# A change to a kernel

A Trainium2 kernel in raw Bass. Each change is traced through the code before it is run; then its result is given, and at the end why.

## The inputs

The reference program's inputs, by name, type and shape:

~~~text
x: float32 [12500, 128]
src: int32 [212500]
dst: int32 [212500]
edge_type_16: int32 [212500]
L0_gnn_weight: float32 [8, 128, 128]
L0_gnn_w_comp: float32 [16, 8]
L0_gnn_h_bias: float32 [128]
L1_gnn_W_neigh: float32 [128, 128]
L1_gnn_W_self: float32 [128, 128]
L1_gnn_b_self: float32 [128]
~~~

## The kernel

This version passes the check below. Parts that the changes do not touch are left out, as marked.

~~~python
import concourse.bass as bass
from concourse import mybir
from contextlib import ExitStack
import math
F32 = mybir.dt.float32
I32 = mybir.dt.int32
ALU = mybir.AluOpType
ACT = mybir.ActivationFunctionType
AX = mybir.AxisListType.X
BF16 = mybir.dt.bfloat16
DVE_ONLY = [mybir.EngineType.DVE]
P = 128
WIN = 16
CPG = 8
UNROLL = 8
SLOTS = 8
AHEAD = 8
WIDE_SLOTS = 4
TPH = 4
QUAD = TPH * P
# ... lines 21 to 27 stand in the diff
EPS = 1e-5
def gnn_kernel(nc, x_in, src, dst, etype, weight, w_comp, h_bias, w_neigh, w_self, b_self, x1_rows, out):
    n_nodes, d = x_in.shape
    (n_edges,) = src.shape
# ... lines 32 to 37 left out
    etiles = -(-n_edges // (P * P))
    chunks = etiles * P
    groups = chunks // CPG
# ... lines 41 to 51 left out
    full_rows = ntiles * P
    nbodies = tiles_p // UNROLL
    assert nodes_p >= n_nodes + WIN and rest_nodes > 0 and tiles_p == TPH * bodies
    last_quad = n_nodes // QUAD
    last_tiles = ntiles - last_quad * TPH
    HALF = UNROLL // 2
    assert full_ntiles == last_quad * TPH + 1
    def done_at(k):
        return groups if k == last_quad else (17 * (k + 1) + 3) // 2
    def front(g):
        return 0 if g < PLAIN else min(FRONT, max(2 * g - 2 - 2 * BEHIND, 0) // 17)
    assert all((max(2 * g - 2 - 2 * BEHIND, 0) * 3856) >> 16 == max(2 * g - 2 - 2 * BEHIND, 0) // 17 for g in range(groups))
# ... lines 64 to 70 stand in the diff
    for q in range(units):
        g0 = (plain_units + q) * UNROLL
        room.append(math.ceil((sum(late_of(g) for g in range(g0, g0 + UNROLL)) + DRIFT) / P))
# ... lines 74 to 79 left out
        before = sum(late_of(g) for g in range(g0, g0 + h))
        after = before + late_of(g0 + h)
# ... lines 82 to 85 left out
    with ctx:
        def sb(name, shape, dt=F32):
            return ctx.enter_context(nc.sbuf_tensor(name, shape, dt))
        def pb(name, shape):
            return ctx.enter_context(nc.psum_tensor(name, shape, F32))
        def sem(name):
            return ctx.enter_context(nc.semaphore(name))
        acc = sb("acc", [P, 2, nodes_p])
        mem = acc[:, :, :].rearrange("p k n -> p (k n)")
# ... lines 95 to 101 left out
        src_t = sb("src_t", [P, chunks + SLOTS * CPG], I32)
        rel_t = sb("rel_t", [P, chunks])
        base = sb("base", [1, chunks], I32)
        span = sb("span", [1, 2], I32)
        ident = sb("ident", [P, P])
        onesm = sb("onesm", [P, P])
        lane_i = sb("lane_i", [P, P], I32)
        lanes = sb("lanes", [P, P])
        lanes_b = sb("lanes_b", [P, P], BF16)
        ones_b = sb("ones_b", [P, P], BF16)
        zeros_b = sb("zeros_b", [P, TPH, widest], BF16)
# ... lines 113 to 117 left out
        thr = sb("thr", [P, etiles + groups])
        padding = sb("padding", [P, etiles])
        expected = sb("expected", [P, etiles])
        lates = sb("lates", [P, etiles])
        lates8 = sb("lates8", [P, etiles])
# ... lines 123 to 128 stand in the diff
        late_b = sb("late_b", [P, UNROLL * CPG], BF16)
        away = sb("away", [P, UNROLL * CPG])
        base_f = sb("base_f", [1, UNROLL * CPG])
        tot_b = sb("tot_b", [UNROLL * CPG, P], BF16)
        dst_1 = sb("dst_1", [P, UNROLL * CPG], I32)
        parts_i = sb("parts_i", [P, TPH, UNROLL * CPG], I32)
# ... lines 135 to 152 left out
        xt = sb("xt", [P, TPH, P])
        rdeg = sb("rdeg", [P, 2, QUAD])
        stats = sb("stats", [P, 2, TPH, 6])
# ... lines 156 to 160 left out
        due = sb("due", [P, etiles])
        late = sb("late", [P, 2])
# ... lines 163 to 170 left out
        work0 = first_layer(chunks).rearrange("p (t e) -> p t e", t=etiles)
# ... lines 172 to 174 left out
        sums = first_layer(2 * CPG * n_bases * WIN)
        zsb = sums.rearrange("p (u c b n) -> p u c b n", u=2, c=CPG, b=n_bases)
        halves = first_layer(2 * 2 * HALF * P)
        eoh = halves[:, 0:2 * HALF * P].rearrange("p (h q e) -> p h q e", h=2, q=HALF)
        erep = halves[:, 2 * HALF * P:2 * 2 * HALF * P].rearrange("p (h q e) -> p h q e", h=2, q=HALF).bitcast(I32)
        wb = first_layer(n_bases * d).rearrange("p (b o) -> p b o", b=n_bases)
        work1 = a.rearrange("p u c b n -> p (u c b n)")[:, 4 * CPG * n_bases * WIN - chunks:4 * CPG * n_bases * WIN].rearrange("p (t e) -> p t e", t=etiles)
        work2 = a.rearrange("p u c b n -> p (u c b n)")[:, 0:chunks].rearrange("p (t e) -> p t e", t=etiles)
        work3 = xt[:, 1, :]
        late_mem = acc[:, 1, 2 * SHIFT:2 * SHIFT + 4 * CPG * REACH]
        oh2 = late_mem.rearrange("p (u c n) -> p u c n", u=4, c=CPG)
        pick_mem = acc[:, 1, 2 * SHIFT + 4 * CPG * REACH:nodes_p].bitcast(BF16)
        to_lane = pick_mem[:, 0:UNROLL * CPG * P].rearrange("p (u c n) -> p u c n", u=UNROLL, c=CPG)
        pick_mem = pick_mem[:, UNROLL * CPG * P:]
        to_col = pick_mem[:, 0:UNROLL * CPG * most].rearrange("p (u x) -> p u x", u=UNROLL)
        pick_mem = pick_mem[:, UNROLL * CPG * most:]
# ... lines 191 to 203 stand in the diff
                  for z in zps]
        lbank = [z[:, 0] for z in zbanks]
        class Sweep:
# ... lines 207 to 223 left out
        class Norm:
            def __init__(self, n):
# ... lines 226 to 232 left out
                self.turned = sem(f"q_turned{n}")
                self.xt_ready = sem(f"q_xt_ready{n}")
                self.product = sem(f"q_product{n}")
                self.deg = sem(f"q_deg{n}")
# ... lines 237 to 239 left out
                self.stats = sem(f"q_stats{n}")
# ... lines 241 to 254 left out
        s_relc = sem("s_relc")
# ... lines 256 to 263 left out
        s_dl = sem("s_dl")
# ... lines 265 to 267 left out
        s_lo = sem("s_lo")
        s_tr = sem("s_tr")
        s_trc = sem("s_trc")
# ... lines 271 to 276 stand in the diff
        quads = [(q, min(TPH, etiles - q)) for q in range(0, etiles, TPH)]
        with nc.Block() as block:
            @block.sync
            def _(sp):
                sp.dma_start(src_i[:, 0, :], src[0:P * P].rearrange("(p e) -> p e", e=P)).then_inc(s_first, 16)
                sp.wait_ge(s_pad, 2)
                for dram, tile, t0 in ((dst, dst_i, 0), (src, src_i, 1)):
# ... lines 284 to 299 left out
            def _(pool):
# ... lines 301 to 305 left out
                nc.gpsimd.memset(ident[:, :], 0.0).then_inc(s_pl, 1)
# ... lines 307 to 310 left out
                nc.gpsimd.memset(src_t[:, chunks:chunks + SLOTS * CPG], 0).then_inc(s_const, 1)
# ... lines 312 to 318 left out
            def _(act):
                act.wait_ge(s_first, 16)
                nc.scalar.copy(work3, src_i[:, 0, :]).then_inc(s_firstf, 1)
                act.wait_ge(s_firstt, 1)
                nc.scalar.copy(idx[:, :, :].rearrange("p s c -> p (s c)"), tps[0][:, 0, 0:SLOTS * CPG]).then_inc(w1.idx_ready, SLOTS)
                act.wait_ge(s_ids, 96)
                nc.scalar.copy(work0, src_i).then_inc(s_srcf, 1)
                act.wait_ge(s_bias, 16)
                parts = [(0, SHIFT, zero), (SHIFT, 2 * SHIFT, bias_col), (2 * SHIFT, nodes_p // 2, zero),
                         (nodes_p // 2, nodes_p, zero)]
                assert len(parts) == len(quads)
                act.wait_ge(s_pad, 3)
                for k, (q, m) in enumerate(quads):
                    act.wait_ge(s_tr, k + 1)
# ... lines 333 to 342 stand in the diff
                nc.vector.memset(src_i[:, etiles - 1, :], 0).then_inc(s_pad, 1)
                nc.vector.memset(zero[:, :], 0.0).then_inc(s_pad, 1)
                nc.vector.memset(onesm[:, :], 1.0)
                nc.vector.memset(epst[:, :], EPS)
# ... lines 347 to 352 stand in the diff
                nc.vector.tensor_scalar(rel_of_p_i[:, :], part_i[:, :], n_rels - 1, None, ALU.bitwise_and).then_inc(s_dl, 1)
                nc.vector.tensor_copy(lanes[:, :], lane_i[:, :]).then_inc(s_dl, 1)
                nc.vector.tensor_copy(part_f[:, 0:1], part_i[:, :]).then_inc(s_dl, 1)
                nc.vector.tensor_scalar(padding[:, :], count_i[:, 0:etiles], float(full_chunks), None,
                                        ALU.is_ge).then_inc(s_dl, 1)
                dve.wait_ge(s_dl, 4)
                nc.vector.tensor_copy(rel_of_p[:, :], rel_of_p_i[:, :])
                nc.vector.tensor_scalar(count_i[:, 0:etiles], count_i[:, 0:etiles], 3, None,
# ... lines 361 to 366 stand in the diff
                                        ALU.add).then_inc(s_dl, 1)
                nc.vector.tensor_scalar(xt[:, 0, :], lanes[:, :], float(P // 2), part_f[:, 1:2], ALU.is_ge,
                                        ALU.is_equal).then_inc(s_dl, 1)
                nc.vector.tensor_scalar(due[:, :], count_i[:, 0:etiles], QUAD / 8.5, -QUAD / 8.5, ALU.mult, ALU.add).then_inc(s_dl, 1)
                dve.wait_ge(s_dl, 10)
                nc.vector.tensor_scalar(count_v[:, :], count_v[:, :], 0.0, 3856.0, ALU.max, ALU.mult).then_inc(s_dl, 1)
                nc.vector.tensor_tensor(tri64[:, :], tri64[:, :], xt[:, 0, :], ALU.mult).then_inc(s_dl, 1)
# ... lines 374 to 376 left out
                nc.vector.tensor_scalar(thr[:, :], count_v[:, :], float(FRONT), float(QUAD), ALU.min,
                                        ALU.mult).then_inc(s_dl, 1)
                dve.wait_ge(s_dl, 14)
# ... lines 380 to 440 stand in the diff
                nc.vector.tensor_tensor(span8, units_in[:, 1, :, 0:UNROLL * CPG - 8],
                                        units_in[:, 1, :, 8:UNROLL * CPG], ALU.subtract).then_inc(s_dl, 1)
                nc.vector.tensor_tensor(gap1, seen[:, 3, 0:P - 1], seen[:, 2, 1:P],
                                        ALU.subtract).then_inc(s_dl, 1)
                nc.vector.tensor_reduce(verdict[0:etiles, 4:5], seen[:, 0, :], AX, ALU.max).then_inc(s_dl, 1)
                nc.vector.tensor_reduce(verdict[0:etiles, 5:6], seen[:, 0, :], AX, ALU.min).then_inc(s_dl, 1)
                dve.wait_ge(s_dl, 40)
                for s in range(1, 9):
                    n = UNROLL * CPG - s
                    nc.vector.tensor_tensor(wide_by[:, s - 1, :, 0:n], units_in[:, 3, :, s:s + n], units_in[:, 2, :, 0:n],
                                            ALU.subtract)
                    last = nc.vector.tensor_tensor(short_of[:, s - 1, :, 0:n], units_in[:, 1, :, 0:n],
                                                   units_in[:, 1, :, s - 1:s - 1 + n], ALU.subtract)
# ... lines 454 to 456 left out
                nc.vector.tensor_reduce(verdict[0:etiles, 3:4], gap1, AX, ALU.max).then_inc(s_dl, 1)
# ... lines 458 to 465 left out
                nc.vector.tensor_reduce(verdict[0:etiles, 7:8], wide_by.rearrange("p s h c -> p (s h c)"), AX,
                                        ALU.max).then_inc(s_dl, 1)
                nc.vector.tensor_scalar(verdict[0:etiles, 4:5], verdict[0:etiles, 4:5], -float(DRIFT), None,
                                        ALU.add).then_inc(s_dl, 1)
                nc.vector.tensor_scalar(verdict[0:etiles, 5:6], verdict[0:etiles, 5:6], -1.0, -float(DRIFT), ALU.mult,
                                        ALU.add).then_inc(s_dl, 1)
                nc.vector.tensor_scalar(verdict[0:etiles, 6:7], verdict[0:etiles, 6:7], float(P), None,
                                        ALU.add).then_inc(s_dl, 1)
                dve.wait_ge(s_dl, 45)
                nc.vector.tensor_scalar(verdict[0:etiles, 7:8], verdict[0:etiles, 7:8], float(P - 1), None,
                                        ALU.add).then_inc(s_dl, 1)
# ... lines 477 to 482 stand in the diff
                    dve.wait_ge(s_rowp, k + 1)
                    nc.vector.tensor_copy(base[0:1, q * P:(q + m) * P].rearrange("p (t e) -> p t e", t=m),
                                          lbank[k % 2][0:1, 0:m, :]).then_inc(s_relc, 1)
                dve.wait_ge(s_relc, 2 * len(quads))
                dve.wait_ge(s_rowp, len(quads) + 1)
                nc.vector.tensor_reduce(flags[0:1, 0:2], lbank[0][0:1, 0:2, :], AX, ALU.max).then_inc(s_dl, 1)
                dve.wait_ge(s_dl, 51)
                nc.vector.tensor_copy(span[0:1, 0:1], flags[0:1, 0:1]).then_inc(s_dl, 1)
                nc.vector.tensor_scalar(flags[0:1, 2:3], flags[0:1, 0:1], float(WIN), None, ALU.is_lt).then_inc(s_dl, 1)
                dve.wait_ge(s_dl, 53)
                nc.vector.scalar_tensor_tensor(out=span[0:1, 1:2], in0=flags[0:1, 1:2], scalar=0.0,
                                               in1=flags[0:1, 2:3], op0=ALU.is_le, op1=ALU.mult).then_inc(s_dl, 1)
# ... lines 495 to 498 left out
            def _(pe):
                pe.wait_ge(s_const, 5)
                pe.wait_ge(s_firstf, 1)
                nc.tensor.transpose(tps[0][:, 0, :], work3, ident[:, :]).then_inc(s_firstt, 1)
# ... lines 503 to 505 left out
                for k, (q, m) in enumerate(quads):
                    if k:
                        pe.wait_ge(s_relc, k)
                    for j in range(m):
                        last = nc.tensor.transpose(tps[1][:, j, :], work2[:, q + j, :], ident[:, :])
                    last.then_inc(s_trr, 1)
                    if k == 0:
# ... lines 513 to 518 stand in the diff
                nc.tensor.matmul(checks[0:etiles, 2, :], lo, ident[:, :], start=True, stop=True)
                nc.tensor.matmul(checks[0:etiles, 3, :], hi, ident[:, :], start=True, stop=True).then_inc(s_chk, 1)
                for k, (q, m) in enumerate(quads):
                    if k >= 2:
                        pe.wait_ge(s_relc, len(quads) + k - 1)
                    for j in range(m):
                        last = nc.tensor.matmul(lbank[k % 2][0:1, j, :], lo[:, q + j:q + j + 1], ident[:, :],
                                                start=True, stop=True)
                    last.then_inc(s_rowp, 1)
                pe.wait_ge(s_relc, 2 * len(quads) - 1)
                pe.wait_ge(s_lo, 3)
                nc.tensor.matmul(lbank[0][0:1, 0, :], wide, ident[:, :], start=True, stop=True)
                nc.tensor.matmul(lbank[0][0:1, 1, :], late[:, 0:1], ident[:, :], start=True, stop=True).then_inc(s_rowp, 1)
                for k, (q, m) in enumerate(quads):
                    if k:
                        pe.wait_ge(s_trc, k)
# ... lines 535 to 540 stand in the diff
        in_order = nc.values_load(span[0:1, 1:2], min_val=0, max_val=1,
                                  skip_runtime_bounds_check_because="a comparison's result")
        def gather_groups(pool, w, table, first=0):
            def body(i, us):
# ... lines 545 to 564 left out
        def stage_first_indices(w):
            for s in range(SLOTS):
                nc.scalar.copy(idx[:, s, :], src_t[:, s * CPG:(s + 1) * CPG]).then_inc(w.idx_ready, 1)
        def stage_indices(w, i, u):
            nc.scalar.copy(idx[:, u % SLOTS, :],
                           src_t[:, bass.ds((i * UNROLL + u + SLOTS) * CPG, CPG)]).then_inc(w.idx_ready, 1)
# ... lines 571 to 576 left out
        def add_group(dve, w, i, u, ready, kinds):
# ... lines 578 to 582 left out
            for c in range(CPG):
# ... lines 584 to 586 left out
                add = nc.vector.tensor_tensor(target, target, yps[u % 2][:, 0:kinds, c, :], ALU.add)
                add.then_inc(w.rmw if c < CPG - 1 else w.group_added, 1)
        def next_sweep(dve, w):
            nc.vector.tensor_scalar(lane[:, :], lane[:, :], float(WIN), None, ALU.add).then_inc(w.moved, 1)
# ... lines 591 to 593 left out
        def load_relations_by_body(sp, w):
# ... lines 595 to 601 left out
            def last_half():
# ... lines 603 to 610 left out
                sp.dma_start(erep[0:part, 1, HALF - 1, :],
                             etype[g0:e0].rearrange("(c e) -> c e", e=P).unsqueeze(1)
                             .to_broadcast([last_group_chunks, n_rels, P])).then_inc(w.relations_in[1], 16)
# ... lines 614 to 624 left out
        def copy_sums(act, w, i, u, indices=True):
            act.wait_ge(w.y_done, i * UNROLL + u + 1)
            act.wait_ge(w.z_done, i * UNROLL + u + 1 + 2)
            nc.scalar.copy(zsb[:, u % 2], zps[u % 2][:, :, :, :]).then_inc(w.z_copied, 1)
            if indices:
                stage_indices(w, i, u)
        def scale_onehot(dve, w, i, u):
            g = i * UNROLL + u
            h = u // HALF
            if u % HALF == 0:
                dve.wait_ge(w.wc_ready, i * 2 + h + 1)
                dve.wait_ge(w.relations_in[h], (i + 1) * 16 * HALF)
                nc.vector.tensor_scalar(eoh[:, h], erep[:, h], rel_of_p[:, 0:1], None,
                                        ALU.is_equal).then_inc(w.eoh_ready, 1)
# ... lines 639 to 776 left out
        n1, n2 = Norm("_o1"), Norm("_o2")
        with nc.If(in_order):
# ... lines 779 to 794 left out
            ruled = sem("ruled")
            step = sem("pick_step")
            loaded1, loaded2 = (n1.loaded, n1.loaded_late), (n2.loaded, n2.loaded_late)
            stored1, stored2 = (n1.stored, n1.stored_late), (n2.stored, n2.stored_late)
            unit_cols = UNROLL * CPG
# ... lines 800 to 824 left out
            turned = {k: banks[bank_of["quad", k]].rearrange("p (t e) -> p t e", t=TPH) for k in range(all_quads)}
# ... lines 826 to 862 left out
            with nc.Block() as block:
# ... lines 864 to 1004 left out
                def _(act):
                    def roots_of(n, k):
                        act.wait_ge(n.stats, k + 1)
# ... lines 1008 to 1019 left out
                    def clear_quad(k):
                        n0 = k * QUAD
                        act.wait_ge(n1.product, k + 1)
                        nc.scalar.copy(mem[:, SHIFT + n0:SHIFT + n0 + QUAD],
                                       zero[:, 0:1].to_broadcast([P, QUAD])).then_inc(n1.zeroed, 1)
                        act.wait_ge(stored1[k % 2], stores(k))
                        nc.scalar.copy(mem[:, 2 * SHIFT + n0:2 * SHIFT + n0 + QUAD],
                                       bias_col[:, 0:1].to_broadcast([P, QUAD])).then_inc(n1.zeroed, 1)
                    for g in range(groups + 6):
                        if g < groups:
                            act.wait_ge(w1.z_done, g + 1)
                            after(act, w1.y_done, g - 1)
                            nc.scalar.copy(zsb[:, g % 2], zps[g % 2][:, :, :, :]).then_inc(w1.z_copied, 1)
# ... lines 1033 to 1039 left out
                    for k in range(all_quads):
                        m = tiles_of(k)
                        act.wait_ge(n2.turned, k + 1)
                        after(act, n2.product, k)
                        nc.scalar.copy(xt[:, 0:m, :], tps[1][:, 0:m, :]).then_inc(n2.xt_ready, 1)
# ... lines 1045 to 1047 left out
                def _(dve):
                    def add_windows(n, k, base_n, sums):
# ... lines 1050 to 1052 left out
                        nc.vector.tensor_tensor(xout[:, k % 2, 0:m], xin[:, k % 2, 0:m], sums[:, 0:m, :],
                                                ALU.add).then_inc(n.added, 1)
                    def quad_stats(n, k):
# ... lines 1056 to 1064 left out
                        last.then_inc(n.stats, 1)
                    def quad_factors(n, k):
# ... lines 1067 to 1070 left out
                        nc.vector.scalar_tensor_tensor(out=shift[:, :], in0=mv[:, :, 0], scalar=-1.0, in1=rstd[:, :],
                                                       op0=ALU.mult, op1=ALU.mult).then_inc(n.factors, 1)
                    def quad_done(k):
                        if k >= 2:
                            dve.wait_ge(stored1[k % 2], stores(k - 2))
                        add_windows(n1, k, 16 * (k // 2 + 1) + (16 if k == last_quad else 0), turned[k])
# ... lines 1077 to 1079 left out
                    def quad_out(k):
                        if k >= 2:
                            dve.wait_ge(stored2[k % 2], 16 * (k // 2))
                        add_windows(n2, k, 32 * (k // 2 + 1) + (16 if k == last_quad else 0), tps[1])
                        quad_stats(n2, k)
                        quad_factors(n2, k)
                    def quad_means(k):
                        m = tiles_of(k)
# ... lines 1088 to 1093 stand in the diff
                    def relations_onehot(m):
                        h = m % 2
                        after(dve, w1.wc_ready, m - 1)
                        dve.wait_ge(w1.relations_in[h], (m // 2 + 1) * 16 * HALF)
                        nc.vector.tensor_scalar(eoh[:, h], erep[:, h], rel_of_p[:, 0:1], None,
                                                ALU.is_equal).then_inc(w1.eoh_ready, 1)
                    def scale(g):
                        m = g // HALF
                        after(dve, rows_read, g - 3)
                        nc.vector.tensor_tensor(
                            oh1[:, g % 4], rel_t[:, g * CPG:(g + 1) * CPG].unsqueeze(2).to_broadcast([P, CPG, WIN]),
                            lane[:, :].unsqueeze(1).to_broadcast([P, CPG, WIN]), ALU.is_equal).then_inc(w1.onehot, 1)
# ... lines 1106 to 1108 left out
                        nc.vector.tensor_tensor(
                            a[:, g % 4], oh1[:, g % 4].unsqueeze(2).to_broadcast([P, CPG, n_bases, WIN]),
                            wcp[:, m % 2, g % HALF, :].rearrange("p (c b) -> p c b", c=CPG).unsqueeze(3)
                            .to_broadcast([P, CPG, n_bases, WIN]), ALU.mult).then_inc(w1.a_ready, 1)
                    def add_sums(g):
# ... lines 1114 to 1119 left out
                        for c in range(CPG):
# ... lines 1121 to 1123 left out
                            add = nc.vector.tensor_tensor(target, target, windows[g][:, first:3, c, :], ALU.add)
                            add.then_inc(w1.rmw if c < CPG - 1 else w1.group_added, 1)
                    half_cols = (groups - PLAIN) * CPG // 2
                    for part in range(2):
                        c0 = PLAIN * CPG + part * half_cols
# ... lines 1129 to 1131 left out
                        nc.vector.tensor_tensor(
# ... lines 1133 to 1135 left out
                            ALU.is_ge).then_inc(marked, 1)
                        dve.wait_ge(marked, 2 * part + 1)
                        nc.vector.scalar_tensor_tensor(out=src_t[:, c0:c0 + half_cols], in0=away_rows,
                                                       scalar=float(full_rows), in1=src_t[:, c0:c0 + half_cols],
                                                       op0=ALU.mult, op1=ALU.add).then_inc(marked, 1)
                    dve.wait_ge(marked, 4)
                    dve.sem_inc(late_seen, 1)
                    nc.vector.memset(mem[:, nodes_p:nodes_p + 2 * SHIFT], 0.0).then_inc(marked, 1)
# ... lines 1144 to 1147 left out
                    for g in range(groups + 4):
# ... lines 1149 to 1152 left out
                        if 2 <= g < groups + 2:
                            add_sums(g - 2)
                        if g in out_at:
# ... lines 1156 to 1162 stand in the diff
                    nc.vector.reciprocal(deg_cols[:, :], deg_cols[:, :]).then_inc(inverse, 1)
                    def late_onehot(j):
                        if j < PLAIN:
                            target = oh1[:, j % 4]
                            rel = rel_t[:, j * CPG:(j + 1) * CPG]
                            wide_by = WIN
                        else:
                            c0 = (j - PLAIN) * CPG
                            dve.wait_ge(picked, in_unit(j * CPG + late_chunks(j) - 1) + 1)
                            target = oh2[:, j % 4]
                            rel = rel_l[:, c0:c0 + CPG]
# ... lines 1174 to 1176 left out
                        nc.vector.tensor_tensor(
                            target[:, 0:real], rel[:, 0:real].unsqueeze(2).to_broadcast([P, real, wide_by]),
                            lanes_p[:, 0:wide_by].unsqueeze(1).to_broadcast([P, real, wide_by]),
                            ALU.is_equal).then_inc(w2.onehot, 1)
                    def add_late(j):
                        real = late_chunks(j)
                        wide_by = WIN if j < PLAIN else REACH
                        bases = base[0:1, j * CPG:j * CPG + real] if j < PLAIN else \
                            base_l[0:1, (j - PLAIN) * CPG:(j - PLAIN) * CPG + real]
                        _, starts = nc.values_load_multi_w_load_instructions(
                            bases, engines=DVE_ONLY, min_val=0, max_val=n_nodes,
# ... lines 1188 to 1190 left out
                        for c in range(real):
                            target = mem[:, bass.ds(starts[c], wide_by)]
                            if c:
                                dve.wait_ge(w2.rmw, j * (CPG - 1) + c)
                            add = nc.vector.tensor_tensor(target, target, late_sums[j % 4][:, c, 0:wide_by], ALU.add)
                            add.then_inc(w2.rmw if c < real - 1 else w2.group_added, 1)
# ... lines 1197 to 1204 stand in the diff
                                                ALU.add).then_inc(step, 1)
                    def keep_totals(q):
                        c0 = (plain_units + q) * unit_cols
                        dve.wait_ge(totalled, q + 1)
                        nc.vector.scalar_tensor_tensor(out=dst_1[:, :], in0=rel_t[:, c0:c0 + unit_cols], scalar=1.0,
                                                       in1=own_base[q % 2], op0=ALU.add, op1=ALU.add).then_inc(step, 1)
                        nc.vector.tensor_scalar(parts_i[:, 0, :], src_t[:, c0:c0 + unit_cols], P - 1, None,
                                                ALU.bitwise_and)
                        nc.vector.tensor_scalar(parts_i[:, 1, :], src_t[:, c0:c0 + unit_cols], 7, None,
                                                ALU.arith_shift_right)
                        nc.vector.tensor_copy(tot_b[:, :], unit_totals[q % 2]).then_inc(totals_kept, 1)
                        dve.wait_ge(step, 8 * q + 3)
                        nc.vector.tensor_scalar(parts_i[:, 2, :], dst_1[:, :], P - 1, None, ALU.bitwise_and)
                        nc.vector.tensor_scalar(parts_i[:, 3, :], dst_1[:, :], 7, None,
                                                ALU.arith_shift_right).then_inc(step, 1)
                    def place(q):
                        dve.wait_ge(placed, q + 1)
                        nc.vector.tensor_tensor(pos_i[:, :], away[:, :], places[q % 2], ALU.add).then_inc(step, 1)
                        dve.wait_ge(step, 8 * q + 5)
                        nc.vector.tensor_scalar(place_i[:, 0, :], pos_i[:, :], P - 1, None, ALU.bitwise_and)
                        nc.vector.tensor_scalar(place_i[:, 1, :], pos_i[:, :], 7, None,
                                                ALU.arith_shift_right).then_inc(step, 1)
                        after(dve, split, q * UNROLL)
                        dve.wait_ge(step, 8 * q + 6)
                        nc.vector.tensor_copy(place_b[:, :, :], place_i[:, :, :]).then_inc(step, 1)
                    def show_parts(q):
                        dve.wait_ge(step, 8 * q + 7)
                        nc.vector.tensor_copy(parts_p, parts_i[:, :, :]).then_inc(step, 1)
                        dve.wait_ge(step, 8 * q + 8)
                    def split_group(q, h):
# ... lines 1235 to 1239 left out
                        nc.vector.tensor_tensor(
                            one_col, place_b[:, 1, at].unsqueeze(2).to_broadcast([P, CPG, many]),
                            lanes_p[:, col0:col0 + many].unsqueeze(1).to_broadcast([P, CPG, many]),
                            ALU.is_equal).then_inc(columned, 1)
# ... lines 1244 to 1247 left out
                        nc.vector.tensor_tensor(
# ... lines 1249 to 1251 left out
                            ALU.mult).then_inc(split, 1)
                    def unpack(q):
# ... lines 1254 to 1256 left out
                        nc.vector.tensor_copy(lows[:, :, 0:n], late_parts[q % 2][:, 0:TPH:2, 0:n]).then_inc(unpacked, 1)
                        dve.wait_ge(unpacked, 5 * q + 1)
                        nc.vector.scalar_tensor_tensor(out=dst_f[:, 0:n], in0=late_parts[q % 2][:, 3, 0:n], scalar=float(P),
                                                       in1=lows[:, 1, 0:n], op0=ALU.mult,
                                                       op1=ALU.add).then_inc(unpacked, 1)
                        nc.vector.scalar_tensor_tensor(out=src_f[:, 0:n], in0=late_parts[q % 2][:, 1, 0:n], scalar=float(P),
                                                       in1=lows[:, 0, 0:n], op0=ALU.mult,
                                                       op1=ALU.add).then_inc(unpacked, 1)
# ... lines 1265 to 1272 left out
                    def unpack_last(q):
# ... lines 1274 to 1277 left out
                        nc.vector.tensor_tensor(rel_l[:, l0:l0 + n], dst_f[:, 0:n], late_base[q % 2][:, 0:n],
                                                ALU.subtract).then_inc(picked, 1)
# ... lines 1280 to 1639 left out
def kernel(**inputs):
# ... lines 1641 to 1650 left out
    n_nodes, d = inputs["x"].shape
    step = P * UNROLL
# ... lines 1653 to 1657 left out
~~~

## The check

Each version is built for the chip and then run in the instruction-level simulator with its race detector on. The run must end, and the outputs must be finite and agree with the reference within bounds. A version can fail by a data race, a semaphore race, a deadlock, NaN or inf, wrong values, a read of memory that it has not written, or a refusal by the build. The simulator fills memory that was never written with NaN and refuses most reads of bytes that still belong to an earlier tile.

## Change 1, to the kernel above

~~~diff
--- before.py
+++ after.py
@@ -21,7 +21,7 @@
 SHIFT = 3 * QUAD
 PLAIN = 24
 BEHIND = 8
-FRONT = 20
+FRONT = 19
 DRIFT = 160
 REACH = 64
 FAR = 65536.0
@@ -64,7 +64,7 @@
     assert all(done_at(front(g) - 1) + BEHIND <= g for g in range(groups) if front(g))
     early_share = 16.0 / 17.0 / n_nodes
     def late_of(g):
-        return P * CPG * (1.0 - early_share * QUAD * front(g))
+        return P * CPG * (16.0 / 17.0 - early_share * QUAD * front(g))
     plain_units = PLAIN // UNROLL
     units = bodies - plain_units
     room, first_col = [], [PLAIN * CPG]
@@ -123,6 +123,9 @@
         verdict = sb("verdict", [P, 8])
         steps = sb("steps", [P, etiles * P])
         part_f = sb("part_f", [P, 2])
+        loops_b = sb("loops_b", [P, chunks], BF16)
+        loop_n = sb("loop_n", [P, etiles])
+        orders = sb("orders", [P, 5])
         idx_l = sb("idx_l", [P, late_cols - PLAIN * CPG + CPG], I32)
         rel_l = sb("rel_l", [P, late_cols - PLAIN * CPG + CPG])
         base_l = sb("base_l", [1, late_cols - PLAIN * CPG + CPG], I32)
@@ -191,13 +194,19 @@
         carried = pick_mem[:, 0:UNROLL * CPG * TPH * most].rearrange("p (u x) -> p u x", u=UNROLL)
         src_i = sums[:, 0:chunks].rearrange("p (t e) -> p t e", t=etiles).bitcast(I32)
         dst_i = halves[:, 0:chunks].rearrange("p (t e) -> p t e", t=etiles).bitcast(I32)
-        lo = stats[:, 0, :, :].rearrange("p a b -> p (a b)")[:, 0:etiles]
+        lo_and_end = stats[:, 0, :, :].rearrange("p a b -> p (a b)")[:, 0:etiles + 1]
+        lo = lo_and_end[:, 0:etiles]
+        flat = steps[:, :].rearrange("p (t e) -> p t e", t=etiles)
+        apart = halves[:, 0:chunks].rearrange("p (t e) -> p t e", t=etiles)
+        scratch = sums[:, 0:chunks]
+        next_chunk, next_tile = xt[:, 2, :], xt[:, 3, :]
         hi = stats[:, 1, :, :].rearrange("p a b -> p (a b)")[:, 0:etiles]
         wide = mv[:, 0, 0:1]
         zps = [pb(f"zps{i}", [P, CPG, n_bases, WIN]) for i in range(2)]
         yps = [pb(f"yps{i}", [P, 4, CPG, WIN]) for i in range(2)]
         ybank = [y[:, :, :, :].rearrange("p k c n -> p (k c n)") for y in yps]
         checks = ybank[0].rearrange("p (k e) -> p k e", k=TPH)
+        next_lo = ybank[1][:, 0:etiles]
         tps = [pb(f"tps{i}", [P, TPH, P]) for i in range(2)]
         wcp = tps[0][:, :, :].rearrange("p t e -> p (t e)").rearrange("p (h q k) -> p h q k", h=2, q=HALF)
         zbanks = [z[:, :, :, :].rearrange("p c b n -> p (c b n)").rearrange("p (k t e) -> p k t e", k=2, t=TPH)
@@ -271,6 +280,10 @@
         s_rowp = sem("s_rowp")
         s_tot = sem("s_tot")
         s_chk = sem("s_chk")
+        s_next = sem("s_next")
+        s_order = sem("s_order")
+        s_loops = sem("s_loops")
+        s_loopc = sem("s_loopc")
         table_in = sem("table_in")
         table = nc.dram_tensor("x_x1_rows", (2 * full_rows, 2 * d), F32, kind="Internal").ap()
         deg_rows = nc.dram_tensor("deg_rows", (1, nodes_p), F32, kind="Internal").ap()
@@ -333,10 +346,14 @@
                     nc.scalar.copy(src_t[:, q * P:(q + m) * P], tps[0][:, 0:m, :]).then_inc(s_trc, 1)
                     b0, b1, fill = parts[k]
                     nc.scalar.copy(acc[:, 0, b0:b1], fill[:, 0:1].to_broadcast([P, b1 - b0])).then_inc(s_set, 1)
+                for k, (q, m) in enumerate(quads):
+                    act.wait_ge(s_loops, k + 1)
+                    nc.scalar.copy(loops_b[:, q * P:(q + m) * P], tps[1][:, 0:m, :]).then_inc(s_loopc, 1)
                 act.wait_ge(s_dl, 1)
                 nc.scalar.activation(std[:, 0:1], onesm[:, 0:1], ACT.Sqrt).then_inc(s_al, 1)
                 act.wait_ge(s_al, 1)
                 act.wait_ge(s_set, len(quads))
+                act.wait_ge(s_loopc, len(quads))
             @block.vector
             def _(dve):
                 nc.vector.memset(dst_i[:, etiles - 1, :], int(FAR)).then_inc(s_pad, 1)
@@ -347,6 +364,7 @@
                 nc.vector.memset(ones_b[:, :], 1.0)
                 nc.vector.memset(zeros_b[:, :, :], 0.0)
                 nc.vector.memset(zrow[:, :], 0.0)
+                nc.vector.memset(lo_and_end[:, etiles:etiles + 1], float(n_nodes))
                 dve.wait_ge(s_const, 6)
                 nc.vector.tensor_copy(lane[:, :], lane_i[:, 0:WIN])
                 nc.vector.tensor_copy(lanes_b[:, :], lane_i[:, :])
@@ -361,6 +379,8 @@
                                         ALU.arith_shift_right).then_inc(s_dl, 1)
                 nc.vector.tensor_scalar(part_f[:, 1:2], part_f[:, 0:1], float(P // 2), None, ALU.is_ge).then_inc(s_dl, 1)
                 nc.vector.tensor_scalar(tri_b[:, :], lanes[:, :], part_f[:, 0:1], None, ALU.is_gt)
+                nc.vector.tensor_scalar(next_chunk, lanes[:, :], 1.0, part_f[:, 0:1], ALU.add, ALU.is_equal)
+                nc.vector.tensor_scalar(next_tile, lanes[:, :], 1.0 - P, part_f[:, 0:1], ALU.add, ALU.is_equal)
                 nc.vector.tensor_scalar(tri64[:, :], lanes[:, :], part_f[:, 0:1], None, ALU.is_ge).then_inc(s_dl, 1)
                 dve.wait_ge(s_dl, 7)
                 nc.vector.tensor_scalar(count_v[:, :], count_i[:, :], 2.0, -2.0 - 2.0 * BEHIND, ALU.mult,
@@ -380,61 +400,77 @@
                 nc.vector.scalar_tensor_tensor(out=thr[:, :], in0=count_i[:, :], scalar=float(PLAIN), in1=thr[:, :],
                                                op0=ALU.is_ge, op1=ALU.mult).then_inc(s_dl, 1)
                 dve.wait_ge(s_dl, 15)
-                nc.vector.tensor_scalar(expected[:, :], thr[:, 0:etiles], -early_share * P, float(P), ALU.mult,
+                nc.vector.tensor_scalar(expected[:, :], thr[:, 0:etiles], -early_share * P, P * 16.0 / 17.0, ALU.mult,
                                         ALU.add).then_inc(s_dl, 1)
                 dve.wait_ge(s_ids, 96)
                 nc.vector.tensor_reduce(lo, dst_i, AX, ALU.min).then_inc(s_dl, 1)
-                nc.vector.tensor_copy(work1, dst_i).then_inc(s_dl, 1)
+                nc.vector.tensor_scalar(work1, dst_i, float(n_nodes), None, ALU.min).then_inc(s_dl, 1)
                 dve.wait_ge(s_dl, 18)
                 nc.vector.tensor_scalar(lo, lo, float(n_nodes), None, ALU.min).then_inc(s_lo, 1)
                 dve.wait_ge(s_lo, 1)
                 nc.vector.tensor_tensor(work2, work1, lo.unsqueeze(2).to_broadcast([P, etiles, P]),
                                         ALU.subtract).then_inc(s_relf, 1)
                 dve.wait_ge(s_srcf, 1)
-                nc.vector.tensor_tensor(steps[:, :].rearrange("p (t e) -> p t e", t=etiles), work0,
-                                        thr[:, 0:etiles].unsqueeze(2).to_broadcast([P, etiles, P]), ALU.is_ge).then_inc(s_dl, 1)
-                nc.vector.scalar_tensor_tensor(out=xt[:, 0, :], in0=work1[:, etiles - 1, :], scalar=FAR,
+                nc.vector.tensor_tensor(apart, work0, thr[:, 0:etiles].unsqueeze(2).to_broadcast([P, etiles, P]),
+                                        ALU.is_ge).then_inc(s_dl, 1)
+                nc.vector.scalar_tensor_tensor(out=xt[:, 0, :], in0=work1[:, etiles - 1, :], scalar=float(n_nodes),
                                                in1=work1[:, etiles - 1, :], op0=ALU.is_lt, op1=ALU.mult).then_inc(s_dl, 1)
                 nc.vector.tensor_reduce(hi[:, 0:etiles - 1], work1[:, 0:etiles - 1, :], AX, ALU.max).then_inc(s_dl, 1)
+                nc.vector.tensor_tensor(flat[:, :, 0:P - 1], work1[:, :, 1:P], work1[:, :, 0:P - 1],
+                                        ALU.subtract).then_inc(s_order, 1)
+                dve.wait_ge(s_next, 1)
+                nc.vector.tensor_tensor(flat[:, :, P - 1], next_lo, work1[:, :, P - 1], ALU.subtract).then_inc(s_order, 1)
                 dve.wait_ge(s_dl, 21)
-                nc.vector.tensor_reduce(lates[:, :], steps[:, :].rearrange("p (t e) -> p t e", t=etiles), AX,
-                                        ALU.add).then_inc(s_dl, 1)
+                nc.vector.tensor_reduce(lates[:, :], apart, AX, ALU.add).then_inc(s_dl, 1)
                 nc.vector.tensor_reduce(hi[:, etiles - 1:etiles], xt[:, 0, :], AX, ALU.max).then_inc(s_dl, 1)
+                dve.wait_ge(s_order, 2)
+                nc.vector.tensor_reduce(loop_n[:, :], flat, AX, ALU.add).then_inc(s_order, 1)
                 dve.wait_ge(s_dl, 23)
+                dve.wait_ge(s_order, 3)
+                nc.vector.tensor_tensor(lates[:, :], lates[:, :], loop_n[:, :], ALU.subtract).then_inc(s_order, 1)
+                dve.wait_ge(s_order, 4)
                 nc.vector.scalar_tensor_tensor(out=lates8[:, :], in0=padding[:, :], scalar=float(P), in1=lates[:, :],
                                                op0=ALU.mult, op1=ALU.add).then_inc(s_dl, 1)
                 dve.wait_ge(s_dl, 24)
-                nc.vector.scalar_tensor_tensor(out=lates[:, :], in0=padding[:, :], scalar=28.0, in1=lates[:, :],
+                nc.vector.scalar_tensor_tensor(out=lates[:, :], in0=padding[:, :], scalar=20.0, in1=lates[:, :],
                                                op0=ALU.mult, op1=ALU.add).then_inc(s_dl, 1)
                 dve.wait_ge(s_dl, 25)
                 nc.vector.tensor_tensor(lates[:, :], lates[:, :], expected[:, :], ALU.subtract).then_inc(s_tot, 1)
                 dve.wait_ge(s_tot, 1)
-                nc.vector.tensor_tensor(steps[:, 0:etiles * (P - 1)].rearrange("p (t e) -> p t e", t=etiles),
-                                        work1[:, :, 0:P - 1], work1[:, :, 1:P], ALU.subtract).then_inc(s_dl, 1)
+                nc.vector.tensor_tensor(apart, work0, work1, ALU.not_equal).then_inc(s_dl, 1)
                 nc.vector.tensor_tensor(expected[:, :], hi, due[:, :], ALU.subtract).then_inc(s_dl, 1)
                 nc.vector.tensor_tensor(due[:, :], due[:, :], lo, ALU.subtract).then_inc(s_dl, 1)
                 nc.vector.tensor_tensor(padding[:, :], hi, lo, ALU.subtract).then_inc(s_dl, 1)
                 dve.wait_ge(s_dl, 29)
-                nc.vector.tensor_reduce(verdict[:, 0:1], steps[:, 0:etiles * (P - 1)], AX, ALU.max).then_inc(s_dl, 1)
-                nc.vector.tensor_reduce(verdict[:, 1:2], due[:, :], AX, ALU.max).then_inc(s_dl, 1)
+                nc.vector.tensor_reduce(orders[:, 0:1], steps[:, :], AX, ALU.max).then_inc(s_dl, 1)
+                nc.vector.tensor_reduce(orders[:, 1:2], due[:, :], AX, ALU.max).then_inc(s_dl, 1)
                 nc.vector.tensor_reduce(verdict[:, 3:4], expected[:, :], AX, ALU.max).then_inc(s_dl, 1)
                 nc.vector.tensor_reduce(wide, padding[:, :], AX, ALU.max).then_inc(s_lo, 1)
+                nc.vector.tensor_tensor(apart, apart, flat, ALU.mult).then_inc(s_order, 1)
+                nc.vector.tensor_reduce(orders[:, 3:4], steps[:, :], AX, ALU.min).then_inc(s_order, 1)
+                dve.wait_ge(s_order, 6)
+                nc.vector.tensor_reduce(orders[:, 4:5], apart.rearrange("p t e -> p (t e)"), AX, ALU.max).then_inc(s_order, 1)
                 dve.wait_ge(s_dl, 32)
-                nc.vector.tensor_scalar(verdict[:, 2:3], verdict[:, 3:4], -float(SHIFT - WIN - 2 * QUAD), None,
+                nc.vector.tensor_scalar(orders[:, 0:1], orders[:, 0:1], -1.0, None, ALU.add).then_inc(s_order, 1)
+                nc.vector.tensor_scalar(orders[:, 3:4], orders[:, 3:4], -1.0, None, ALU.mult).then_inc(s_order, 1)
+                nc.vector.tensor_scalar(orders[:, 2:3], verdict[:, 3:4], -float(SHIFT - WIN - 2 * QUAD), None,
                                         ALU.add).then_inc(s_dl, 1)
                 dve.wait_ge(s_dl, 33)
-                nc.vector.tensor_reduce(late[:, 0:1], verdict[:, 0:3], AX, ALU.max).then_inc(s_dl, 1)
+                dve.wait_ge(s_order, 9)
+                nc.vector.tensor_reduce(late[:, 0:1], orders[:, :], AX, ALU.max).then_inc(s_dl, 1)
+                dve.wait_ge(s_dl, 34)
+                nc.vector.tensor_tensor(late[0:1, 0:1], late[0:1, 0:1], lo[0:1, 0:1], ALU.max).then_inc(s_order, 1)
                 for k, (q, m) in enumerate(quads):
                     dve.wait_ge(s_trr, k + 1)
                     nc.vector.tensor_copy(rel_t[:, q * P:(q + m) * P].rearrange("p (t e) -> p t e", t=m),
                                           tps[1][:, 0:m, :]).then_inc(s_relc, 1)
                 dve.wait_ge(s_chk, 1)
-                seen = steps[0:etiles, 2 * P:6 * P].rearrange("p (k e) -> p k e", k=TPH)
+                seen = scratch[0:etiles, 2 * P:6 * P].rearrange("p (k e) -> p k e", k=TPH)
                 units_in = seen.rearrange("p k (h c) -> p k h c", h=2)
                 nc.vector.tensor_copy(seen, checks[0:etiles, :, :]).then_inc(s_dl, 1)
                 dve.wait_ge(s_dl, 35)
-                span8 = steps[0:etiles, 0:P - 16].rearrange("p (h c) -> p h c", h=2)
-                gap1 = steps[0:etiles, 6 * P:7 * P - 1]
+                span8 = scratch[0:etiles, 0:P - 16].rearrange("p (h c) -> p h c", h=2)
+                gap1 = scratch[0:etiles, 6 * P:7 * P - 1]
                 wide_by = xout.rearrange("p s t f -> p (s t f)")[0:etiles, 0:8 * P].rearrange("p (s h c) -> p s h c", s=8, h=2)
                 short_of = xin.rearrange("p s t f -> p (s t f)")[0:etiles, 0:8 * P].rearrange("p (s h c) -> p s h c", s=8, h=2)
                 nc.vector.memset(wide_by, -FAR).then_inc(s_dl, 1)
@@ -477,6 +513,7 @@
                 dve.wait_ge(s_dl, 49)
                 nc.vector.tensor_reduce(late[0:etiles, 1:2], verdict[0:etiles, 3:8], AX, ALU.max).then_inc(s_dl, 1)
                 dve.wait_ge(s_dl, 50)
+                dve.wait_ge(s_order, 10)
                 nc.vector.tensor_tensor(late[0:etiles, 0:1], late[0:etiles, 0:1], late[0:etiles, 1:2],
                                         ALU.max).then_inc(s_lo, 1)
                 for k, (q, m) in enumerate(quads):
@@ -513,6 +550,10 @@
                         for j in range(m):
                             last = nc.tensor.transpose(tps[0][:, j, :], work0[:, q + j, :], ident[:, :])
                         last.then_inc(s_tr, 1)
+                    if k == 0:
+                        nc.tensor.matmul(next_lo, next_chunk, lo, start=True, stop=False)
+                        nc.tensor.matmul(next_lo, next_tile, lo_and_end[:, 1:etiles + 1], start=False,
+                                         stop=True).then_inc(s_next, 1)
                 pe.wait_ge(s_tot, 1)
                 nc.tensor.matmul(checks[0:etiles, 0, :], lates[:, :], tri64[:, :], start=True, stop=True)
                 nc.tensor.matmul(checks[0:etiles, 1, :], lates8[:, :], tri64[:, :], start=True, stop=True)
@@ -535,6 +576,14 @@
                         for j in range(m):
                             last = nc.tensor.transpose(tps[0][:, j, :], work0[:, q + j, :], ident[:, :])
                         last.then_inc(s_tr, 1)
+                pe.wait_ge(s_order, 2)
+                pe.wait_ge(s_relc, len(quads))
+                for k, (q, m) in enumerate(quads):
+                    if k:
+                        pe.wait_ge(s_loopc, k)
+                    for j in range(m):
+                        last = nc.tensor.transpose(tps[1][:, j, :], flat[:, q + j, :], ident[:, :])
+                    last.then_inc(s_loops, 1)
         nc.all_engine_barrier()
         span_v = nc.values_load(span[0:1, 0:1], min_val=0, max_val=n_nodes - 1,
                                 skip_runtime_bounds_check_because="a difference of two node numbers")
@@ -1088,6 +1137,11 @@
                         after(dve, n2.product, k)
                         dve.wait_ge(loaded2[k % 2], 32 * (k // 2 + 1) + (16 if k == last_quad else 0))
                         dve.wait_ge(w2.group_added, final_group(k) + 1)
+                        dve.wait_ge(n2.xt_ready, k + 1)
+                        own = mem[:, k * QUAD:k * QUAD + m * P]
+                        nc.vector.tensor_tensor(own, own, tps[1][:, 0:m, :].rearrange("p t e -> p (t e)"),
+                                                ALU.add).then_inc(n2.deg, 1)
+                        dve.wait_ge(n2.deg, k + 1)
                         nc.vector.tensor_tensor(stage[:, 0:m].rearrange("p t e -> p (t e)"),
                                                 mem[:, k * QUAD:k * QUAD + m * P], rdeg[:, k % 2, 0:m * P],
                                                 ALU.mult).then_inc(n2.staged, 1)
@@ -1156,7 +1210,10 @@
                             quad_done(out_at[g])
                     dve.wait_ge(n1.zeroed, 2 * all_quads)
                     nc.vector.tensor_copy(lanes_p, lanes[:, :]).then_inc(ruled, 1)
-                    dve.wait_ge(ruled, 1)
+                    nc.vector.scalar_tensor_tensor(out=rel_t[:, 0:PLAIN * CPG], in0=loops_b[:, 0:PLAIN * CPG],
+                                                   scalar=float(4 * WIN), in1=rel_t[:, 0:PLAIN * CPG], op0=ALU.mult,
+                                                   op1=ALU.add).then_inc(ruled, 1)
+                    dve.wait_ge(ruled, 2)
                     dve.wait_ge(degrees_in, 16)
                     nc.vector.tensor_scalar(deg_cols[:, :], deg_cols[:, :], 1.0, None, ALU.max).then_inc(inverse, 1)
                     dve.wait_ge(inverse, 1)
@@ -1197,8 +1254,9 @@
                     done = 0
                     def mark_late(q):
                         c0 = (plain_units + q) * unit_cols
-                        nc.vector.tensor_scalar(late_b[:, :], src_t[:, c0:c0 + unit_cols], float(full_rows), None,
-                                                ALU.is_ge).then_inc(step, 1)
+                        nc.vector.scalar_tensor_tensor(out=late_b[:, :], in0=src_t[:, c0:c0 + unit_cols],
+                                                       scalar=float(full_rows), in1=loops_b[:, c0:c0 + unit_cols],
+                                                       op0=ALU.is_ge, op1=ALU.subtract).then_inc(step, 1)
                         nc.vector.tensor_copy(base_f[0:1, :], base[0:1, c0:c0 + unit_cols]).then_inc(bases_kept, 1)
                         dve.wait_ge(step, 8 * q + 1)
                         nc.vector.tensor_scalar(away[:, :], late_b[:, :], -float(P * P), float(P * P), ALU.mult,
~~~

### Trace

1. Hunks in order.
- `FRONT` 20 to 19; `late_of` and `expected` start from 16/17.
- New SBUF: `loops_b` (bf16, chunks), `loop_n`, `orders`.
- New views: `lo_and_end`, `flat` (on `steps`), `apart` (on `halves`, with `dst_i`), `scratch` (on `sums`, with `src_i`), `next_chunk` and `next_tile` (`xt` 2 and 3), `next_lo` (`ybank[1]`).
- New semaphores: `s_next`, `s_order`, `s_loops`, `s_loopc`.
- ACT copies `tps[1]` to `loops_b`.
- DVE clamps `work1` to `n_nodes`, forms differences and orders, subtracts `loop_n`, changes 28 to 20.
- PE gets two `next_lo` matmuls and a loop of `flat` transposes.
- `quad_means` adds `tps[1]` to `mem`; `rel_t` of the plain groups is shifted; `late_b` subtracts loops.

2. Does `next_lo` hold the next chunk's minimum? `next_chunk[p,j]` is 1 where j+1 == p, so row j receives `lo[j+1]`. `next_tile` is 1 where j-127 == p, only j=127, p=0, and receives `lo_and_end[0, t+1]`. The last tile meets the memset value `n_nodes`. The first matmul has `start=True` and the second `start=False` on the same columns, which the Trainium skill's PSUM page describes as clear, overwrite, then add. Out is [128, etiles], within one bank. The algebra is right.

3. Who writes the operands before PE reads? `next_chunk` and `next_tile` read `lanes` and `part_f[:, 0:1]`, both behind `dve.wait_ge(s_dl, 4)`. They precede `tri64`'s s_dl increment. `lo` is finished at s_lo 1, which DVE waits before `work2`, whose s_relf PE must see to transpose `work2`; that PE wait is in left-out lines. The memset of the end column is earlier on the same DVE FIFO. Any hidden alias of `tri64` with `xt` 2 or 3 cannot be seen.

4. Can DVE's `dve.wait_ge(s_next, 1)` deadlock? PE at k=0 needs `work2` (s_relf, already issued) and `work0` (s_srcf from ACT, after s_ids). The k=0 pass has no s_relc wait; that is under `if k:`. So s_next arrives before PE waits for DVE's s_relc 1. DVE then reads `next_lo`, one PSUM input, the other SBUF: legal.

5. s_order by hand: flat body 1, last column 2, wait 2, `loop_n` 3, wait 3, `lates` 4, wait 4, `apart*flat` 5, `orders[3]` 6, wait 6, `orders[4]` 7, `orders[0]` 8, `orders[3]` 9, wait 9, `late[0]` 10, wait 10. s_dl: expected 16, lo 17, work1 18, apart 19, xt 20, hi 21, lates 22, hi 23, lates8 24, lates 25, four to 29, then 30, 31, 32, `orders[2]` 33, late 34, seen 35. All waits agree; s_lo still reaches 3. Only DVE increments s_order, so no other increment can meet these waits.

6. Is memory reused too soon? `apart` replaces `dst_i`, whose readers are s_dl 17 and 18, waited at 18. `scratch` replaces `src_i`; ACT's `copy(work0, src_i)` is waited by s_srcf. `flat` must survive until PE transposes it at the end, and scratch work has moved off `steps`, so nothing printed overwrites it. An early relation load into `halves` would be in left-out lines.

7. Are the orders read complete? Column 1 comes with s_dl 31; 2 with 33; 0, 3 and 4 by s_order 9. All five are written before the [P,5] reduce. The mult on `orders[3]` follows the wait at 6.

8. Loop transposes: PE waits s_order 2 and s_relc 4, so DVE has copied every `rel_t` quad out of `tps[1]`. At k=0, 1, 3 PE waits nothing, s_loopc 1, s_loopc 3; ACT waits s_loops 1, 2, 4. ACT reaches these after its four s_trc copies, which PE fed earlier. No cycle. bf16 holds 0 and 1 exactly when the order check passes.

9. Padding now has rel `n_nodes - lo` instead of something near FAR. Does that corrupt real nodes? A pad edge in the partial chunk lands in row `n_nodes`, and a full pad chunk has lo = `n_nodes`, rel 0, the same row. `nodes_p >= n_nodes + WIN` gives that row storage. Its value may be meaningless but has no real node.

10. Values: step 1 in `flat` marks the last edge of each node. `(src != dst) * flat` must be at most 0, steps must be 0 or 1, and the first lo must be 0; otherwise `in_order` is false and the other path runs. Padding differences are 0. So in the fast path every marked edge is a self loop and each node has exactly one.

11. Are loops removed once and added once in layer 2? In plain groups rel gains 64, beyond `WIN`, and late one-hots wait `ruled` 2. Layer 1 has already read `rel_t`. In later groups `late_b` is 1-1 = 0 for a loop, and `lates` subtracts `loop_n`. A loop below the threshold would give -1, but `front` stays `BEHIND` groups back and the `due` check guards the progress, so loops are late. `own` adds the node's own transposed x1 before division by degree. Consistent with layer 1, which keeps the loops.

12. Constant 20 against 28: a pad chunk's stand-in only has to hold the unit's drift. A drift verdict that fails sends the run down the other path, not to a wrong sum. `room` and `expected` use the same 16/17, so they agree.

13. `quad_means`: is `tps[1]` stable while DVE reads it? `n2.xt_ready` k+1 means ACT's read has ended, so ACT and DVE do not collide there. The next PE write to this bank is the product. If its first matmul waited only for xt_ready, it would race with DVE; if it waits for `n2.staged`, which follows the add on DVE, it is ordered. Those PE lines are left out. Likewise, whether PE turns quad k before waiting `staged` decides a deadlock. ACT's printed order, `turned` then `product` k, gives no cycle by itself. The later `n2.deg` wait orders the add before the multiply.

14. Space: growth is about 2 bytes per chunk plus a few columns, at most some 4 KiB, with `late_cols` shrinking. The total cannot be formed.

15. Weighing: no fault is established in printed lines. The riskiest new access is DVE's read of `tps[1]` in `quad_means`. Its start is closed by `dve.wait_ge(n2.xt_ready, k + 1)`; its end is closed by `n2.staged` if the unseen product waits for it before its first matmul. The forecast is a pass, with a race on that bank as the main residual risk.

Verdict before the run: it passes the check (chance of passing: 66 in 100).

### Result

The version passed the check.

## Why change 1 passed

A near version failed with a data race:

~~~text
PsumBankConflict: PSUM bank conflict (core 0): Activation READ(tps1) and the earlier DVE READ(tps1) both use PSUM bank 7, partitions 0-31, and nothing orders them: the earlier instruction is DVE instruction #2819 and engine Activation is only synchronized with DVE instructions through #2810.
Prior Instruction I-27799 : DVE TensorTensor wait:S[q_turned_o2]>=1 out=[dt.float32@acc_set:[[26624, 128], [1, 512]]] in=[dt.float32@acc_set:[[26624, 128], [1, 512]], dt.float32@tps1_set:[[512, 128], [1, 512]]] op=AluOpType.add  update:S[q_deg_o2]++1
[cut]
~~~

From that version to this one:

~~~diff
--- before.py
+++ after.py
@@ -1138,5 +1138,5 @@
                         dve.wait_ge(loaded2[k % 2], 32 * (k // 2 + 1) + (16 if k == last_quad else 0))
                         dve.wait_ge(w2.group_added, final_group(k) + 1)
-                        dve.wait_ge(n2.turned, k + 1)
+                        dve.wait_ge(n2.xt_ready, k + 1)
                         own = mem[:, k * QUAD:k * QUAD + m * P]
                         nc.vector.tensor_tensor(own, own, tps[1][:, 0:m, :].rearrange("p t e -> p (t e)"),
~~~

The place most easily broken is the new add in `quad_means`, where DVE reads `tps[1]`. PE's `n2.turned` signal also releases ACT, whose `nc.scalar.copy(xt[:, 0:m, :], tps[1][:, 0:m, :])` reads the same bank. The near version held the add with `dve.wait_ge(n2.turned, k + 1)`, so one signal released both readers and nothing ordered them.

Its message names that pair: an Activation READ of `tps1` and DVE's TensorTensor add, which carries `wait:S[q_turned_o2]>=1`, both in PSUM bank 7, partitions 0-31. Neither writes the bank; the Trainium skill's page on PSUM counts reads by two engines in one bank and quadrant as a collision too. That rule decides the case, and the message applies it.

`dve.wait_ge(n2.xt_ready, k + 1)` keeps it right. The copy itself carries `.then_inc(n2.xt_ready, 1)`, so its read has ended before DVE's begins. ACT's next copy waits for a later `turned`. The PE lines that must hold the next write to the bank until DVE has read it are left out; the passing run found no conflict there. A chip run of either version: not run.

The trace in hindsight. The forecast was right. Step 13 decided it: it picked the read of `tps[1]` and closed the ACT side with `n2.xt_ready`, the very line on which the near version differs. The recount of step 5 holds: `s_order` reaches 10 and `s_dl` 35 at `seen`. Steps 3, 6 and 13 left hidden lines open: an alias with `xt`, an early load into `halves`, and PE's wait before the product; step 14 could form no space total. The passing run settles these for the simulator: no race, deadlock or refusal occurred. Step 11's claim that loops are late rests partly on `front` and the `due` check and was not traced group by group; the outputs agreed with the reference.

To carry over. When a change adds a second engine's read of a PSUM bank and quadrant that another engine already reads after the same producer signal, check that one of the two readers waits for the other's completion and not only for the producer, since two unordered reads collide too.
